# A change to a kernel

A Trainium2 kernel in Tile for eight cores. Each change is traced through the code before it is run; then its result is given, and at the end why.

## The inputs

From the reference program:

~~~python
kernel_name = 'mk_conv_preact_d2_conv_nchw512_r2_0f2770'
~~~

The reference program's inputs, by name, type and shape, before any split over the cores:

~~~text
x: bfloat16 [2, 256, 32, 32]
L0_conv_norm_w: bfloat16 [256]
L0_conv_norm_b: bfloat16 [256]
L0_conv_in_proj_w: bfloat16 [1024, 256]
L0_conv_conv_w: bfloat16 [512, 1, 4]
L0_conv_conv_b: bfloat16 [512]
L0_conv_x_proj_w: bfloat16 [48, 512]
L0_conv_dt_proj_w: bfloat16 [512, 16]
L0_conv_dt_proj_b: bfloat16 [512]
L0_conv_A_log: bfloat16 [512, 16]
L0_conv_D: bfloat16 [512]
L0_conv_out_proj_w: bfloat16 [256, 512]
L1_conv_qkv_w: bfloat16 [768, 256]
L1_conv_dw_w: bfloat16 [768, 1, 5, 5]
L1_conv_pw_w: bfloat16 [96, 8, 8]
L1_conv_proj_w: bfloat16 [256, 512]
L1_conv_bn_gamma: bfloat16 [256]
L1_conv_bn_beta: bfloat16 [256]
L1_conv_bn_mean: bfloat16 [256]
L1_conv_bn_var: bfloat16 [256]
~~~

## The kernel

This version passes the check below.

~~~python
import numpy as np
import ml_dtypes
import concourse.bass as bass
from concourse import mybir
F32 = mybir.dt.float32
BF16 = mybir.dt.bfloat16
ACT = mybir.ActivationFunctionType
ALU = mybir.AluOpType
GROUP = ("core_b", "hbm")
TOKENS = 1024
FRONT = 512
SCAN = [(0, 512), (512, 384), (896, 128)]
BLOCKS = 16
SKEW = 4
POOL_WEIGHS = [{2, 5, 8, 11}, {1, 3, 5, 7, 9, 11, 12}, {2, 4, 6, 8, 10, 12}]
ENGINES = {mybir.EngineType.PE, mybir.EngineType.DVE, mybir.EngineType.Activation, mybir.EngineType.Pool}
def input_shard_spec():
    return {
        "x": ("core_a", None, None, None),
        "L0_conv_conv_w": (GROUP, None, None),
        "L0_conv_conv_b": (GROUP,),
        "L0_conv_x_proj_w": (None, GROUP),
        "L0_conv_dt_proj_w": (GROUP, None),
        "L0_conv_dt_proj_b": (GROUP,),
        "L0_conv_A_log": (GROUP, None),
        "L0_conv_D": (GROUP,),
        "L1_conv_qkv_w": (GROUP, None),
        "L1_conv_dw_w": (GROUP, None, None, None),
        "L1_conv_pw_w": (GROUP, None, None),
    }
def _tables():
    p = np.arange(128)
    ident = np.eye(128)
    gather = (np.arange(248)[None, :] == p[:, None] // 16 + 120).astype(np.float64)
    bd8 = (p[:, None] // 8 == p[None, :] // 8).astype(np.float64)
    hm = (p[:, None] // 8 == np.arange(16)[None, :]).astype(np.float64)
    center = np.concatenate([ident - 1 / 256, np.full((128, 128), -1 / 256)], axis=1)
    fold = (p[:, None] % 64 == np.arange(64)[None, :]).astype(np.float64)
    early = np.concatenate([ident, center, gather, bd8, hm, fold], axis=1).astype(ml_dtypes.bfloat16)
    k = np.arange(96)
    head, part, chan = k // 24, (k % 24) // 8, k % 8
    q = np.arange(128)
    late = []
    for m in range(2):
        for c in range(2):
            want = np.where(q < 64, 1, 2) if m == 0 else np.zeros(128)
            match = (4 * c + head[:, None] == (q[None, :] % 64) // 8) & (part[:, None] == want[None, :])
            late += [match, match & (chan[:, None] == q[None, :] % 8)]
    place = (head[:, None] == np.arange(32)[None, :] // 8) & (chan[:, None] == np.arange(32)[None, :] % 8)
    late = np.concatenate(late + [place], axis=1).astype(ml_dtypes.bfloat16)
    gm = (bd8 / 8192).astype(np.float32)
    rep = np.zeros((8, 128, 128))
    for core in range(8):
        mine = (p // 64 == core // 4)[:, None]
        rep[core] = mine * (p[:, None] % 16 == p[None, :] % 16)
    return early, late, gm, rep.astype(ml_dtypes.bfloat16)
def kernel(tc, ins, outs):
    nc = tc.nc
    early_np, late_np, gm_np, rep_np = _tables()
    tabs = {k: nc.inline_tensor(v, name=k + "_tab") for k, v in [("early", early_np), ("late", late_np), ("gm", gm_np), ("rep", rep_np)]}
    with (
        tc.sbuf_pool(name="per", bufs=1) as per,
        tc.sbuf_pool(name="work", bufs=2) as work,
        tc.psum_pool(name="ps", bufs=2) as psum,
    ):
        dtr = [per.tile([128, FRONT], F32, name=f"dtr{k}") for k in range(2)]
        bcr = [per.tile([128, 2 * FRONT], BF16, name=f"bcr{k}") for k in range(2)]
        yr = [per.tile([128, 8, n], BF16, name=f"yr{k}") for k, (_, n) in enumerate(SCAN)]
        x2r = per.tile([128, 8, 256], BF16, name="x2r")
        attr = per.tile([128, 8, 128], BF16, name="attr")
        finr = per.tile([128, 2, 2, TOKENS], BF16, name="finr")
        landing = dict(dtr=dtr, bcr=bcr, yr=yr, x2r=x2r, attr=attr, finr=finr)
        received = [t[:] for t in dtr + bcr + yr + [x2r, attr, finr]]
        with tc.collective(replica_groups=[list(range(8))], shared_outs=received, sems=len(SCAN) + 6) as cc:
            sems = list(cc.sems)
            def exchange(*pairs, **pattern):
                sem = sems.pop()
                inc = sum(cc.remote_dma_broadcast_einops(dst, src, remote_sem=sem, **pattern) for dst, src in pairs)
                cc.wait_inc(sem, inc, acquire=[dst for dst, _ in pairs])
            with tc.manual_schedule(engines=ENGINES):
                _body(tc, nc, ins, outs[0], tabs, per, work, psum, exchange, **landing)
def _body(tc, nc, ins, out, tabs, per, work, psum, exchange, dtr, bcr, yr, x2r, attr, finr):
    V, S, G, T = nc.vector, nc.scalar, nc.gpsimd, nc.tensor
    def bank(tag, dtype=F32):
        width = 512 if dtype == F32 else 1024
        return psum.tile([128, width], dtype, name="b" + tag, tag=tag, bufs=1 if tag in "yz" else 2)
    xt = [per.tile([128, TOKENS], BF16, name=f"xt{c}") for c in range(2)]
    xsrc = ins["x"][0].rearrange("c h w -> c (h w)")
    nc.sync.dma_start(out=xt[0][:], in_=xsrc[0:128, :])
    S.dma_start(out=xt[1][:], in_=xsrc[128:256, :])
    early = per.tile([128, tabs["early"].shape[1]], BF16, name="early")
    nc.sync.dma_start(out=early[:], in_=tabs["early"][:, :])
    cuts = np.cumsum([0, 128, 256, 248, 128, 16, 64])
    ident, center, gath, bd8, hm, fold = [early[:, a:b] for a, b in zip(cuts[:-1], cuts[1:])]
    rows_a = per.tile([7, 128], BF16, name="rows_a")
    for k, name in enumerate(["norm_w", "norm_b"]):
        G.dma_start(out=rows_a[2 * k : 2 * k + 2, :], in_=ins["L0_conv_" + name][:].rearrange("(c p) -> c p", p=128))
    for k, name in enumerate(["conv_b", "dt_proj_b", "D"]):
        G.dma_start(out=rows_a[4 + k : 5 + k, :], in_=ins["L0_conv_" + name][:].unsqueeze(0))
    cw = per.tile([128, 4], BF16, name="cw")
    G.dma_start(out=cw[:], in_=ins["L0_conv_conv_w"][:, 0, :])
    gm = per.tile([128, 128], F32, name="gm")
    nc.sync.dma_start(out=gm[:], in_=tabs["gm"][:, :])
    pid = nc.sync.partition_id()
    wi = per.tile([128, 2, 256], BF16, name="wi")
    wi_src = ins["L0_conv_in_proj_w"][:, :].rearrange("(s q p) c -> q p s c", s=2, q=4)
    nc.sync.dma_start(out=wi[:], in_=wi_src[bass.ds(pid % 4, 1)].rearrange("a p s c -> (a p) s c"))
    wx = per.tile([48, 128], BF16, name="wx")
    nc.sync.dma_start(out=wx[:], in_=ins["L0_conv_x_proj_w"][:, :])
    rep = per.tile([128, 128], BF16, name="rep")
    nc.sync.dma_start(out=rep[:], in_=tabs["rep"][bass.ds(pid, 1), :, :].rearrange("a p c -> (a p) c"))
    wdt = per.tile([128, 16], BF16, name="wdt")
    nc.sync.dma_start(out=wdt[:], in_=ins["L0_conv_dt_proj_w"][:, :])
    alog = per.tile([16, 128], BF16, name="alog")
    nc.sync.dma_start(out=alog[:], in_=ins["L0_conv_A_log"][:, :].rearrange("(k d) n -> k (d n)", k=16))
    wo = per.tile([128, 2, 512], BF16, name="wo")
    nc.sync.dma_start(out=wo[:], in_=ins["L0_conv_out_proj_w"][:, :].rearrange("(c p) d -> p c d", p=128))
    late = per.tile([96, tabs["late"].shape[1]], BF16, name="late")
    nc.sync.dma_start(out=late[:], in_=tabs["late"][:, :])
    dwn = per.tile([96, 2, 25], BF16, name="dwn")
    pwn = per.tile([96, 2, 8], BF16, name="pwn")
    nc.sync.dma_start(out=dwn[:], in_=ins["L1_conv_dw_w"][:, 0, :, :].rearrange("(c p) a b -> p c (a b)", c=2))
    nc.sync.dma_start(out=pwn[:], in_=ins["L1_conv_pw_w"][:, :, :].rearrange("(c g) o i -> (g o) c i", c=2))
    wq = per.tile([96, 2, 256], BF16, name="wq")
    nc.sync.dma_start(out=wq[:], in_=ins["L1_conv_qkv_w"][:, :].rearrange("(c p) d -> p c d", p=96))
    rows_b = per.tile([8, 128], BF16, name="rows_b")
    for k, name in enumerate(["gamma", "beta", "mean", "var"]):
        nc.sync.dma_start(out=rows_b[2 * k : 2 * k + 2, :], in_=ins["L1_conv_bn_" + name][:].rearrange("(c p) -> c p", p=128))
    wp = per.tile([128, 2, 4, 2, 64], BF16, name="wp")
    for c in range(2):
        for g in range(2):
            nc.sync.dma_start(
                out=wp[:, c, :, g, :],
                in_=ins["L1_conv_proj_w"][128 * c : 128 * c + 128, 256 * g : 256 * g + 256].rearrange("p (j i) -> p j i", j=4))
    eps = per.tile([128, 1], F32, name="eps")
    V.memset(eps[:], 1e-5)
    tiny = per.tile([128, 1], F32, name="tiny")
    V.memset(tiny[:], 1e-15)
    half = per.tile([128, 8], F32, name="half")
    V.memset(half[:], -0.5)
    ones = per.tile([128, 1], BF16, name="ones")
    V.memset(ones[:], 1.0 / 256.0)
    blank = per.tile([128, 512], BF16, name="blank")
    V.memset(blank[:], 0.0)
    xin = per.tile([128, TOKENS + 4], BF16, name="xin")
    V.memset(xin[:, 0:4], 0.0)
    warm = per.tile([128, 2], F32, name="warm")
    S.activation(warm[:, 0:1], eps[:], ACT.Abs_reciprocal_sqrt, bias=eps[:])
    grp = T.snap(T.partition_id() // 4)
    def heat(n, tag="z"):
        t = bank(tag)
        for _ in range(n):
            T.matmul(t[:], blank[:, 0:128], blank[:], start=True, stop=True)
    def put(t, views):
        col = 0
        for v in views:
            rows, width = v.shape[0], v.free_size()
            T.transpose(t[0:width, col : col + rows], v, ident[0:rows, 0:rows])
            col += rows
    def inverse_std(dst, var, table):
        if table:
            S.activation(dst, var, ACT.Abs_reciprocal_sqrt, bias=eps[:])
        else:
            V.tensor_scalar(var, var, 0.0, 1e-5, ALU.max, ALU.add)
            G.tensor_tensor(dst, var, half[:, 0 : var.free_size()], ALU.pow)
    def group_scale(parts, name):
        g = bank("g")
        for k, st in enumerate(parts):
            T.matmul(g[:, 0:4], gm[:], st, start=(k == 0), stop=(k == len(parts) - 1))
        var = per.tile([128, 2], F32, name=name + "v")
        mean = per.tile([128, 2], F32, name=name + "m")
        V.tensor_copy(mean[:], g[:, 0:2])
        V.tensor_tensor(var[:], mean[:], mean[:], ALU.mult)
        V.tensor_tensor(var[:], g[:, 2:4], var[:], ALU.subtract)
        scale = per.tile([128, 2], F32, name=name + "s")
        inverse_std(scale[:], var[:], True)
        shift = per.tile([128, 2], F32, name=name + "t")
        V.scalar_tensor_tensor(shift[:], mean[:], -1.0, scale[:], ALU.mult, ALU.mult)
        return scale, shift
    def token_stats(src, sq, n):
        nb = n // 128
        st = bank("g")
        for w, pair in enumerate([src, sq]):
            for b in range(nb):
                for c in range(2):
                    T.matmul(st[:, nb * w + b : nb * w + b + 1], pair[c][:, 128 * b : 128 * b + 128], ones[:], start=(c == 0), stop=(c == 1))
        return st
    def token_scale(st, n, table, dst):
        nb = n // 128
        var = work.tile([128, 4], F32, name="lnv")
        V.tensor_copy(var[:, 0:nb], st[:, 0:nb])
        yield
        V.tensor_tensor(var[:, 0:nb], var[:, 0:nb], var[:, 0:nb], ALU.mult)
        yield
        V.tensor_tensor(var[:, 0:nb], st[:, nb : 2 * nb], var[:, 0:nb], ALU.subtract)
        inverse_std(dst, var[:, 0:nb], table)
    def run(*steps):
        live = list(steps)
        while live:
            live = [g for g in live if next(g, live) is not live]
    def spread(cols, n):
        bc = bank("g")
        for b in range(n // 128):
            T.matmul(bc[:, 128 * b : 128 * b + 128], cols[:, b : b + 1].to_broadcast([128, 128]), ident, start=True, stop=True)
        return bc
    def centered(src, mats, n, tags):
        res = [bank(tag) for tag in tags]
        for o in range(2):
            for c in range(2):
                T.matmul(res[o][:, 0:n], mats(o, c), src[c], start=(c == 0), stop=(c == 1))
        return res
    img = [per.tile([128, 36, 36], BF16, name=f"img{m}") for m in range(2)]
    vT = per.tile([128, 8, 130], BF16, name="vT")
    taps = [per.tile([128, 25, 32], BF16, name=f"taps{m}") for m in range(2)]
    bnf = per.tile([128, 4, 2], F32, name="bnf")
    small = {}
    for m in range(2):
        G.memset(img[m][:], 0.0)
    G.memset(vT[:, :, 128:130], 1.0)
    heat(7)
    xg = [per.tile([128, TOKENS], BF16, name=f"xg{c}") for c in range(2)]
    xc = per.tile([128, TOKENS], BF16, name="xc")
    sz = per.tile([128, TOKENS], BF16, name="sz")
    st1 = per.tile([128, 4], F32, name="st1")
    for c in range(2):
        V.tensor_scalar(xg[c][:], xt[c][:], 1.0, 0.0, ALU.mult, ALU.add, accum_out=st1[:, c : c + 1])
        S.activation((xc if c == 0 else sz)[:], xt[c][:], ACT.Square, accum_out=st1[:, 2 + c : 3 + c])
    s1, t1 = group_scale([st1[:]], "g1")
    heat(3)
    t = bank("y", BF16)
    put(t, [rows_a[:]])
    vec = per.tile([128, 7], F32, name="vec")
    vecb = per.tile([128, 7], BF16, name="vecb")
    S.copy(vecb[:], t[:, 0:7])
    S.copy(vec[:], t[:, 0:7])
    tw = bank("dt")
    for c in range(2):
        T.matmul(tw[:, 128 * c : 128 * c + 128], vecb[:, c : c + 1].to_broadcast([128, 128]), ident, start=True, stop=True)
    wrow = per.tile([128, 2, 128], BF16, name="wrow")
    S.copy(wrow[:].rearrange("p a b -> p (a b)"), tw[:, 0:256])
    cmat = per.tile([128, 2, 2, 128], BF16, name="cmat")
    for o in range(2):
        for c in range(2):
            G.tensor_tensor(cmat[:, o, c, :], wrow[:, o, :], center[:, 0:128] if o == c else center[:, 128:256], ALU.mult)
    bounds = per.tile([128, 2, 2], F32, name="bounds")
    G.tensor_scalar(bounds[:, 0, :], vec[:, 2:4], -1.0, -10.0, ALU.mult, ALU.add)
    G.tensor_scalar(bounds[:, 1, :], vec[:, 2:4], -1.0, 10.0, ALU.mult, ALU.add)
    wiT = per.tile([128, 4, 128], BF16, name="wiT")
    t = bank("y", BF16)
    put(t, [wi[:, s, 128 * c : 128 * c + 128] for s in range(2) for c in range(2)])
    S.copy(wiT[:].rearrange("p a b -> p (a b)"), t[:, 0:512])
    cdiag = per.tile([128, 5, 128], BF16, name="cdiag")
    cwf = per.tile([128, 4], F32, name="cwf")
    G.tensor_copy(cwf[:], cw[:])
    for k in range(4):
        G.tensor_scalar(cdiag[:, k, :], ident, cwf[:, k : k + 1], None, ALU.mult)
    bin_ = per.tile([128, 2], F32, name="bin")
    wxT = per.tile([128, 48], BF16, name="wxT")
    dtp = [per.tile([16, FRONT], F32, name=f"dtp{k}") for k in range(2)]
    bcp = [per.tile([16, 2, FRONT], BF16, name=f"bcp{k}") for k in range(2)]
    fr = [slice(FRONT * k, FRONT * k + FRONT) for k in range(2)]
    sq, pu, pz, st, bc, xl = {}, {}, {}, {}, {}, {}
    def apply_group(k):
        for c in range(2):
            V.tensor_scalar(xg[c][:, fr[k]], xt[c][:, fr[k]], s1[:, c : c + 1], t1[:, c : c + 1], ALU.mult, ALU.add)
        for c in range(2):
            V.tensor_scalar(xg[c][:, fr[k]], xg[c][:, fr[k]], 10.0, -10.0, ALU.min, ALU.max)
    def square(k):
        sq[k] = [work.tile([128, FRONT], BF16, name="sq", bufs=4) for _ in range(2)]
        for c in range(2):
            S.activation(sq[k][c][:], xg[c][:, fr[k]], ACT.Square)
    def stats(k):
        st[k] = token_stats([xg[c][:, fr[k]] for c in range(2)], [q[:] for q in sq[k]], FRONT)
    def normalize(k):
        xl[k] = []
        for o in range(2):
            v = work.tile([128, FRONT], BF16, name=f"xl{o}")
            xl[k].append(v)
            V.tensor_tensor(v[:], pu[k][o][:], rrow[k][:], ALU.mult)
            yield
            V.tensor_scalar(v[:], v[:], bounds[:, 0, o : o + 1], bounds[:, 1, o : o + 1], ALU.max, ALU.min)
            yield
    rrow = {}
    def row(k):
        bc = spread(invb[k], FRONT)
        rrow[k] = work.tile([128, FRONT], BF16, name="rrow")
        S.copy(rrow[k][:], bc[:])
    def in_proj(k, s):
        for c in range(2):
            T.matmul(pz[k][s][:], wiT[:, 2 * s + c, :], xl[k][c][:], start=(c == 0), stop=(c == 1))
    def causal_conv(k, tag):
        pc = bank(tag)
        for j in range(4):
            T.matmul(pc[:], cdiag[:, j, :], xin[:, 1 + fr[k].start + j : 1 + fr[k].stop + j], start=(j == 0), stop=(j == 3))
        return pc
    def x_proj(k):
        pd = [bank(tag) for tag in "yzg"]
        for w in range(3):
            T.matmul(pd[w][0:16, :], wxT[:, 16 * w : 16 * w + 16], xc[:, fr[k]], start=True, stop=True)
        return pd
    def send_front(k):
        exchange((dtr[k][:], dtp[k][:]), (bcr[k][:], bcp[k][:].rearrange("p a f -> p (a f)")), repeat="R p f -> S (R p) f")
    invb = [per.tile([128, 4], BF16, name=f"invb{k}") for k in range(2)]
    apply_group(0)
    square(0)
    apply_group(1)
    heat(3)
    stats(0)
    pu[0] = centered([xg[c][:, fr[0]] for c in range(2)], lambda o, c: cmat[:, o, c, :], FRONT, ["dx", "dx"])
    run(token_scale(st[0], FRONT, True, invb[0][:]))
    sq[1] = [work.tile([128, FRONT], BF16, name="sq", bufs=4) for _ in range(2)]
    for c in range(2):
        V.tensor_tensor(sq[1][c][:], xg[c][:, fr[1]], xg[c][:, fr[1]], ALU.mult)
    row(0)
    t = bank("y")
    for s in range(2):
        for c in range(2):
            T.matmul(t[:, s : s + 1], wiT[:, 2 * s + c, :], vecb[:, 2 + c : 3 + c], start=(c == 0), stop=(c == 1))
    V.tensor_copy(bin_[:], t[:, 0:2])
    t = bank("y", BF16)
    put(t, [wx[:]])
    V.tensor_copy(wxT[:], t[:, 0:48])
    stats(1)
    pu[1] = centered([xg[c][:, fr[1]] for c in range(2)], lambda o, c: cmat[:, o, c, :], FRONT, ["dt", "dt"])
    S.activation(warm[:, 1:2], rrow[0][:, 0:1], ACT.Silu)
    run(token_scale(st[1], FRONT, False, invb[1][:]), normalize(0))
    sel = per.tile([128, 128, 16], BF16, name="sel")
    G.tensor_copy(sel[:], ident.unsqueeze(2).to_broadcast([128, 128, 16]))
    wdr = per.tile([128, 8, 16], BF16, name="wdr")
    G.tensor_copy(wdr[:], wdt[:].unsqueeze(1).to_broadcast([128, 8, 16]))
    G.tensor_scalar(cdiag[:, 4, :], ident, vec[:, 6:7], None, ALU.mult)
    masked = [per.tile([96, 2, 16, 8], BF16, name=f"pwm{m}") for m in range(2)]
    tap_lhs = [[late[:, 256 * (2 * m + c) : 256 * (2 * m + c) + 256] for c in range(2)] for m in range(2)]
    for m in range(2):
        for c in range(2):
            G.tensor_tensor(masked[m][:, c], pwn[:, c].unsqueeze(1).to_broadcast([96, 16, 8]), tap_lhs[m][c][:, 0:128].rearrange("p (a b) -> p a b", b=8), ALU.mult)
    heat(2)
    row(1)
    pz[0] = [bank("dx") for _ in range(2)]
    in_proj(0, 0)
    V.tensor_scalar(xin[:, 4 : 4 + FRONT], pz[0][0][:], bin_[:, 0:1], None, ALU.add)
    in_proj(0, 1)
    pc = causal_conv(0, "y")
    S.activation(xc[:, fr[0]], pc[:], ACT.Silu, bias=vec[:, 4:5])
    run(normalize(1))
    pz[1] = [bank("dt") for _ in range(2)]
    pd = x_proj(0)
    S.copy(dtp[0][:], pd[0][0:16, :])
    V.tensor_copy(bcp[0][:, 0, :], pd[1][0:16, :])
    S.copy(bcp[0][:, 1, :], pd[2][0:16, :])
    send_front(0)
    in_proj(1, 0)
    V.tensor_scalar(xin[:, 4 + FRONT : 4 + 2 * FRONT], pz[1][0][:], bin_[:, 0:1], None, ALU.add)
    in_proj(1, 1)
    S.activation(sz[:, fr[0]], pz[0][1][:], ACT.Silu, bias=bin_[:, 1:2])
    own = per.tile([128, 1], F32, name="own")
    V.tensor_reduce(own[:], rep[:, 0:16], mybir.AxisListType.X, ALU.add)
    t = bank("g", BF16)
    put(t, [wdr[:].rearrange("p a b -> p (a b)"), alog[:]])
    wdT = per.tile([128, 128], F32, name="wdT")
    V.tensor_scalar(wdT[:], t[:, 0:128], own[:], None, ALU.mult)
    nega = per.tile([128, 16], F32, name="nega")
    V.tensor_scalar(nega[:], t[:, 128:144], 82.5, None, ALU.min)
    pc = causal_conv(1, "z")
    S.activation(xc[:, fr[1]], pc[:], ACT.Silu, bias=vec[:, 4:5])
    S.activation(sz[:, fr[1]], pz[1][1][:], ACT.Silu, bias=bin_[:, 1:2])
    S.activation(warm[:, 1:2], sz[:, TOKENS - 1 :], ACT.Softplus)
    for m in range(2):
        pt = bank("g")
        for c in range(2):
            T.matmul(pt[:, 0:32], masked[m][:, c].rearrange("p a b -> p (a b)"), late[:, 1024:1056], start=(c == 0), stop=(c == 1))
        for c in range(2):
            T.matmul(pt[:, 32:57], tap_lhs[m][c][:, 128:256], dwn[:, c, :], start=(c == 0), stop=(c == 1))
        small[m] = per.tile([128, 57], BF16, name=f"taps{m}s")
        V.tensor_copy(small[m][:], pt[:, 0:57])
    def make_taps(m):
        G.tensor_tensor(taps[m][:], small[m][:, 0:32].unsqueeze(1).to_broadcast([128, 25, 32]), small[m][:, 32:57].unsqueeze(2).to_broadcast([128, 25, 32]), ALU.mult)
    woT = per.tile([128, 4, 256], BF16, name="woT")
    wqT = per.tile([128, 2, 192], BF16, name="wqT")
    wqq = per.tile([128, 2, 128], BF16, name="wqq")
    wpT = per.tile([128, 4, 256], BF16, name="wpT")
    bns = per.tile([128, 2, 2], F32, name="bns")
    def late_weights():
        for dst, src in [(woT, lambda c, j: wo[:, c, 128 * j : 128 * j + 128]), (wpT, lambda c, j: wp[:, c, j].rearrange("p g i -> p (g i)"))]:
            for c in range(2):
                t = bank("g", BF16)
                put(t, [src(c, j) for j in range(4)])
                yield
                S.copy(dst[:, :, 128 * c : 128 * c + 128], t[:, 0:512].rearrange("p (j o) -> p j o", j=4))
        for c in range(2):
            t = bank("g", BF16)
            put(t, [wq[:, r, 128 * c : 128 * c + 128] for r in range(2)])
            yield
            src = t[:, 0:192].rearrange("p (h s i) -> p s h i", h=8, s=3)
            for s in range(2):
                S.copy(wqT[:, c, 64 * s : 64 * s + 64].rearrange("p (h i) -> p h i", h=8), src[:, s + 1])
                S.copy(wqq[:, c, 64 * s : 64 * s + 64].rearrange("p (h i) -> p h i", h=8), src[:, 0])
        t = bank("g", BF16)
        put(t, [rows_b[:]])
        yield
        S.copy(bnf[:].rearrange("p a b -> p (a b)"), t[:, 0:8])
    dt = per.tile([128, TOKENS], BF16, name="dt")
    dtx = per.tile([128, TOKENS], BF16, name="dtx")
    brep = per.tile([128, TOKENS], BF16, name="brep")
    crep = per.tile([128, TOKENS], BF16, name="crep")
    def spread_bc(k):
        pr = [bank("g") for _ in range(2)]
        for w in range(2):
            T.matmul(pr[w][:], rep[:], bcr[k][:, w * FRONT : w * FRONT + FRONT], start=True, stop=True)
        return pr
    def steps_dt(k):
        pdt = bank("dt")
        T.matmul(pdt[:], wdT[:], dtr[k][:], start=True, stop=True)
        S.activation(dt[:, fr[k]], pdt[:], ACT.Softplus, bias=vec[:, 5:6])
    selw = sel[:].rearrange("p a b -> p (a b)")
    yg = per.tile([128, TOKENS], BF16, name="yg")
    x2 = per.tile([128, 8, 256], BF16, name="x2")
    st2 = per.tile([128, len(SCAN), 4], F32, name="st2")
    oc = [per.tile([128, TOKENS], BF16, name=f"oc{c}") for c in range(2)]
    last = len(SCAN) - 1
    def hold():
        for _ in range(0 if done_exp else 3):
            yield
    def layer_tail(k):
        lo, n = SCAN[k]
        ch, nb = slice(lo, lo + n), n // 128
        sq = []
        for c in range(2):
            po = bank("g")
            for j in range(4):
                T.matmul(po[:, 0:n], woT[:, j, 128 * c : 128 * c + 128], yr[k][:, bass.ds(grp * 4 + j, 1), :].rearrange("p a f -> p (a f)"), start=(j == 0), stop=(j == 3))
            yield
            V.tensor_scalar(oc[c][:, ch], po[:, 0:n], 10.0, -10.0, ALU.min, ALU.max)
        yield
        yield from hold()
        for c in range(2):
            q = work.tile([128, 512], BF16, name="sq", bufs=4)
            S.activation(q[:, 0:n], oc[c][:, ch], ACT.Square)
            sq.append(q[:, 0:n])
        yield
        st = token_stats([oc[c][:, ch] for c in range(2)], sq, n)
        yield
        inv = work.tile([128, 4], BF16, name="lni")
        run(token_scale(st, n, bool(done_exp), inv[:, 0:nb]))
        yield
        yield from hold()
        bc = spread(inv, n)
        r = work.tile([128, 512], BF16, name="rrow")
        S.copy(r[:, 0:n], bc[:, 0:n])
        yield
        mid = centered([oc[c][:, ch] for c in range(2)], lambda o, c: center[:, 0:128] if o == c else center[:, 128:256], n, ["g", "g"])
        yield
        o2 = [work.tile([128, 512], BF16, name=f"xl{c}") for c in range(2)]
        for c in range(2):
            V.tensor_tensor(o2[c][:, 0:n], mid[c][:, 0:n], r[:, 0:n], ALU.mult)
            if n > 256:
                yield
        for c in range(2):
            x2v = x2[:, lo // 128 : lo // 128 + nb, 128 * c : 128 * c + 128]
            V.tensor_scalar(o2[c][:, 0:n], o2[c][:, 0:n], -10.0, None, ALU.max)
            V.scalar_tensor_tensor(
                x2v, o2[c][:, 0:n].rearrange("p (s f) -> p s f", f=128), 10.0, xt[c][:, ch].rearrange("p (s f) -> p s f", f=128),
                ALU.min, ALU.add, accum_out=st2[:, k, c : c + 1])
            if n > 256:
                yield
        yield from hold()
        for c in range(2):
            x2v = x2[:, lo // 128 : lo // 128 + nb, 128 * c : 128 * c + 128]
            q = work.tile([128, 4, 128], BF16, name="sq2")
            S.activation(q[:, 0:nb, :], x2v, ACT.Square, accum_out=st2[:, k, 2 + c : 3 + c])
    blocks = [(k, i) for k in range(len(SCAN)) for i in range(BLOCKS)]
    hs = {(k, i): per.tile([128, SCAN[k][1]], BF16, name=f"h{k}_{i}") for k, i in blocks if k < 2}
    for k, i in blocks[2 * BLOCKS :]:
        hs[k, i] = hs[k - 2, i][:, 0 : SCAN[k][1]]
    py, aa, bs, ws = {}, {}, {}, {}
    def feed_b(k, i, direct=False):
        lo, n = SCAN[k]
        p2 = bank("dx")
        T.matmul(p2[:, 0:n], selw[:, 128 * i : 128 * i + 128], dtx[:, lo : lo + n], start=True, stop=True)
        b = work.tile([128, 512], BF16, name="bb", bufs=SKEW + 2)
        if direct:
            V.tensor_tensor(b[:, 0:n], p2[:, 0:n], brep[:, lo : lo + n], ALU.mult)
        else:
            u = work.tile([128, 512], BF16, name="u", bufs=SKEW + 1)
            S.copy(u[:, 0:n], p2[:, 0:n])
            G.tensor_tensor(b[:, 0:n], u[:, 0:n], brep[:, lo : lo + n], ALU.mult)
        bs[k, i] = b
    def feed_a(k, i):
        lo, n = SCAN[k]
        p1 = bank("dt")
        T.matmul(p1[:, 0:n], selw[:, 128 * i : 128 * i + 128], dt[:, lo : lo + n], start=True, stop=True)
        a = work.tile([128, 512], F32, name="a", bufs=SKEW + 2)
        S.activation(a[:, 0:n], p1[:, 0:n], ACT.Exp, scale=nega[:, i : i + 1])
        aa[k, i] = a
    def scan(k, i):
        n = SCAN[k][1]
        a, b = aa[k, i], bs.pop((k, i))
        init = 0.0 if k == 0 else hs[k - 1, i][:, SCAN[k - 1][1] - 1 :]
        V.tensor_tensor_scan(hs[k, i][:], a[:, 0:n], b[:, 0:n], init, ALU.mult, ALU.add)
    def weigh(k, i):
        lo, n = SCAN[k]
        w = work.tile([128, 512], BF16, name="w", bufs=5)
        (G if i in POOL_WEIGHS[k] else V).tensor_tensor(w[:, 0:n], hs[k, i][:], crep[:, lo : lo + n], ALU.mult)
        ws[k, i] = w
    def gather(k, i):
        lo, n = SCAN[k]
        if i == 0:
            py[k] = bank("yz"[k % 2])
        T.matmul(py[k][:, 0:n], gath[:, 120 - 8 * i : 248 - 8 * i], ws.pop((k, i))[:, 0:n], start=(i == 0), stop=False)
        if i == BLOCKS - 1:
            T.matmul(py[k][:, 0:n], cdiag[:, 4, :], xc[:, lo : lo + n], start=False, stop=True)
    def gate(k):
        lo, n = SCAN[k]
        V.tensor_tensor(yg[:, lo : lo + n], py[k][:, 0:n], sz[:, lo : lo + n], ALU.mult)
        exchange((yr[k][:], yg[:, lo : lo + n]), repeat="R p f -> S p R f")
    weights = late_weights()
    tails, due, done_exp = {}, {}, []
    make_taps(0)
    make_taps(1)
    steps_dt(0)
    pr = spread_bc(0)
    V.tensor_copy(brep[:, fr[0]], pr[0][:])
    S.activation(nega[:], nega[:], ACT.Exp)
    pd = x_proj(1)
    V.tensor_copy(dtp[1][:], pd[0][0:16, :])
    V.tensor_tensor(dtx[:, fr[0]], dt[:, fr[0]], xc[:, fr[0]], ALU.mult)
    V.tensor_scalar(nega[:], nega[:], -1.0, None, ALU.mult)
    for i in range(2):
        feed_b(0, i, True)
    V.tensor_copy(crep[:, fr[0]], pr[1][:])
    total = len(blocks) + SKEW + 1
    for step in range(total):
        at = lambda d: blocks[step - d] if 0 <= step - d < len(blocks) else None
        if at(0):
            if step >= 2:
                feed_b(*at(0))
            feed_a(*at(0))
            if at(0) == blocks[-1]:
                S.activation(warm[:, 0:1], aa[blocks[-1]][:, 0:1], ACT.Abs_reciprocal_sqrt, bias=eps[:])
                done_exp.append(True)
        if at(SKEW):
            scan(*at(SKEW))
        if at(SKEW + 1) and at(SKEW + 1)[1] < BLOCKS - 1:
            weigh(*at(SKEW + 1))
        if at(SKEW) and at(SKEW)[1] == BLOCKS - 1:
            weigh(*at(SKEW))
        for d in [SKEW + 3, SKEW + 2, SKEW + 1]:
            if at(d) and (at(d)[1] < BLOCKS - 2 if d == SKEW + 3 else at(d)[1] == BLOCKS - 3 + (SKEW + 3 - d) and at(SKEW + 1)[1] == BLOCKS - 1):
                gather(*at(d))
        if at(SKEW + 1) and at(SKEW + 1)[1] == BLOCKS - 1:
            k = at(SKEW + 1)[0]
            gate(k)
            if k < last:
                tails[k], due[k] = layer_tail(k), step + [6, 100][k]
        if step == 2:
            S.copy(bcp[1][:, 0, :], pd[1][0:16, :])
        if step == 3:
            S.copy(bcp[1][:, 1, :], pd[2][0:16, :])
            send_front(1)
        if step == 8:
            pr = spread_bc(1)
            S.copy(brep[:, fr[1]], pr[0][:])
            S.copy(crep[:, fr[1]], pr[1][:])
        if step == 12:
            steps_dt(1)
        if step == 15:
            V.tensor_tensor(dtx[:, fr[1]], dt[:, fr[1]], xc[:, fr[1]], ALU.mult)
        if step > 17:
            next(weights, None)
        for k in tails:
            if step >= due[k]:
                next(tails[k], None)
    for _ in weights:
        pass
    for k in range(last - 1):
        run(tails[k])
    for _ in range(4):
        next(tails[last - 1], None)
    run(tails[last - 1], layer_tail(last))
    G.tensor_scalar(bns[:, 0, :], bnf[:, 3, :], 1e-5, None, ALU.add)
    G.tensor_tensor(bns[:, 0, :], bns[:, 0, :], half[:, 0:2], ALU.pow)
    G.tensor_tensor(bns[:, 0, :], bns[:, 0, :], bnf[:, 0, :], ALU.mult)
    G.tensor_tensor(bns[:, 1, :], bnf[:, 2, :], bns[:, 0, :], ALU.mult)
    G.tensor_tensor(bns[:, 1, :], bnf[:, 1, :], bns[:, 1, :], ALU.subtract)
    exchange((x2r[:], x2[:]), rearrange="R p S f -> S p R f")
    s2, t2 = group_scale([st2[:, k, :] for k in range(len(SCAN))], "g2")
    heat(4, "z")
    xn = xg
    for k in range(2):
        for c in range(2):
            dst = xn[c][:, 512 * k : 512 * k + 512].rearrange("p (s f) -> p s f", f=128)
            src = x2[:, 4 * k : 4 * k + 4, 128 * c : 128 * c + 128]
            if k + c == 2:
                S.activation(dst, src, ACT.Identity, bias=t2[:, c : c + 1], scale=s2[:, c : c + 1])
            else:
                V.tensor_scalar(dst, src, s2[:, c : c + 1], t2[:, c : c + 1], ALU.mult, ALU.add)
    qall = dtx
    kT = per.tile([128, 8, 128], BF16, name="kT")
    def project(m, w, tag):
        for k in range(2):
            pq = bank(tag)
            for c in range(2):
                T.matmul(pq[:], w[:, c, 0:128], xn[c][:, 512 * k : 512 * k + 512], start=(c == 0), stop=(c == 1))
            dst = img[m][:, 2 + 16 * k : 18 + 16 * k, 2:34]
            src = pq[:].rearrange("p (a b) -> p a b", a=16)
            if k == 0:
                S.copy(dst, src)
            else:
                V.tensor_copy(dst, src)
            if m == 1:
                S.activation(qall[0:64, 512 * k : 512 * k + 512], pq[0:64, :], ACT.Relu)
    def conv(image, banks):
        for step in range(13):
            for r, m in image.items():
                for c in range(4):
                    tap = 2 * step + c // 2
                    if tap >= 25:
                        continue
                    dy, dx = divmod(tap, 5)
                    y0 = 16 * (c % 2) + dy
                    T.matmul(
                        banks[r][32 * c : 32 * c + 32, :].rearrange("p (a b) -> p a b", a=16),
                        taps[m][32 * r : 32 * r + 32, tap, :],
                        img[m][32 * r : 32 * r + 32, y0 : y0 + 16, dx : dx + 32],
                        start=(step == 0), stop=(tap >= 23), tile_position=(32 * r, 32 * c),
                    )
            yield step
    def evacuate(banks, name):
        parts = []
        for r, b in enumerate(banks):
            part = per.tile([128, 512], BF16, name=f"part{name}{r}")
            if r % 2:
                S.copy(part[:], b[:])
            else:
                V.tensor_copy(part[:], b[:])
            parts.append(part)
        return parts
    def turn(parts, tag):
        pk = bank(tag)
        for r in range(2):
            for b in range(4):
                col = 128 * b + 64 * r
                T.matmul(pk[:, col : col + 64], parts[r][:, 128 * b : 128 * b + 128], fold, start=True, stop=True)
        return pk[:].rearrange("p (b r z i) -> p z b r i", b=4, r=2, z=2)
    def lanes(t, z):
        return t[:, 4 * z : 4 * z + 4, 64:128].rearrange("p b (r i) -> p b r i", r=2)
    def agg_query(k):
        pa = bank("dt")
        for r in range(2):
            T.matmul(pa[64 + 32 * r : 96 + 32 * r, :], fold[:, 32 * k : 32 * k + 32], pq[r][:], start=True, stop=True, tile_position=(0, 64 + 32 * r))
        dst = qall[64:128, 512 * k : 512 * k + 512]
        if k == 0:
            V.tensor_scalar(dst, pa[64:128, :], 0.0, None, ALU.max)
        else:
            S.activation(dst, pa[64:128, :], ACT.Relu)
    project(0, wqT, "dx")
    project(1, wqq, "dt")
    for k in range(2):
        pk = bank("g")
        for b in range(4):
            for c in range(2):
                T.matmul(pk[:, 128 * b : 128 * b + 128], xn[c][:, 128 * (4 * k + b) : 128 * (4 * k + b) + 128], wqT[:, c, 0:128], start=(c == 0), stop=(c == 1))
        pv = pk[:].rearrange("p (b c) -> p b c", b=4)
        V.tensor_scalar(kT[:, 4 * k : 4 * k + 4, 0:64], pv[:, :, 0:64], 0.0, None, ALU.max)
        S.copy(vT[:, 4 * k : 4 * k + 4, 0:64], pv[:, :, 64:128])
    bx = [bank(tag) for tag in ["dx", "dx", "dt", "dt"]]
    for _ in conv({0: 0, 1: 0, 2: 1, 3: 1}, bx):
        pass
    pk_ = evacuate(bx[0:2], "k")
    pq = evacuate(bx[2:4], "q")
    bv = {r: bank("g") for r in [2, 3]}
    for step in conv({2: 0, 3: 0}, bv):
        if step == 6:
            pv = turn(pk_, "y")
            for z in range(2):
                V.tensor_scalar(lanes(kT, z), pv[:, z], 0.0, None, ALU.max)
        if step == 10:
            agg_query(0)
    pv_ = evacuate([bv[2], bv[3]], "v")
    agg_query(1)
    pks = bank("z")
    for b in range(8):
        T.matmul(pks[:, 0:2], kT[:, b, :], vT[:, b, 128:130], start=(b == 0), stop=(b == 7))
    ks = per.tile([128, 1], F32, name="ks")
    V.tensor_copy(ks[:], pks[:, 0:1])
    ksm = per.tile([128, 128], BF16, name="ksm")
    V.tensor_scalar(ksm[:], bd8, ks[:], None, ALU.mult)
    pv = turn(pv_, "y")
    S.copy(lanes(vT, 0), pv[:, 0])
    S.copy(lanes(vT, 1), pv[:, 1])
    att = xc
    pden, pn, root = [], [], []
    for k in range(2):
        pden.append(bank("dx"))
        T.matmul(pden[k][:], ksm[:], qall[:, 512 * k : 512 * k + 512], start=True, stop=True)
    pvk = bank("z")
    for b in range(8):
        T.matmul(pvk[:, 0:128], kT[:, b, :], vT[:, b, 0:128], start=(b == 0), stop=(b == 7))
    vk = per.tile([128, 128], BF16, name="vk")
    V.tensor_tensor(vk[:], pvk[:, 0:128], bd8, ALU.mult)
    for k in range(2):
        pn.append(bank("dt"))
        T.matmul(pn[k][:], vk[:], qall[:, 512 * k : 512 * k + 512], start=True, stop=True)
    for k in range(2):
        root.append(work.tile([128, 512], F32, name="root"))
        S.activation(root[k][:], pden[k][:], ACT.Abs_reciprocal_sqrt, bias=tiny[:])
        S.activation(root[k][:], root[k][:], ACT.Square)
        V.tensor_tensor(att[:, 512 * k : 512 * k + 512], pn[k][:], root[k][:], ALU.mult)
    xb = per.tile([128, 2, 2, 128], BF16, name="xb")
    exchange((attr[:], att[:].rearrange("p (s f) -> p s f", s=8)), rearrange="R p S f -> S p R f")
    for b in range(2):
        for c in range(2):
            V.tensor_scalar(xb[:, b, c, :], x2r[:, 4 * b, 128 * c : 128 * c + 128], bns[:, 1, c : c + 1], None, ALU.add)
    heat(8, "dx")
    fin = per.tile([128, 2, 2, 128], BF16, name="fin")
    for b in range(2):
        pf = bank("g")
        for c in range(2):
            for j in range(4):
                T.matmul(pf[:, 128 * c : 128 * c + 128], wpT[:, j, 128 * c : 128 * c + 128], attr[:, 4 * b + j, :], start=(j == 0), stop=(j == 3))
        for c in range(2):
            V.scalar_tensor_tensor(fin[:, b, c, :], pf[:, 128 * c : 128 * c + 128], bns[:, 0, c : c + 1], xb[:, b, c, :], ALU.mult, ALU.add)
        exchange((finr[:, b], fin[:, b]), repeat="R p c f -> S p c (R f)")
    for b in range(2):
        for c in range(2):
            nc.sync.dma_start(out=out[b, 128 * c : 128 * c + 128].rearrange("c h w -> c (h w)"), in_=finr[:, b, c, :])
~~~

## The check

Each version is built for the chip and then run in the instruction-level simulator with its race detector on. The run must end, and the outputs must be finite and agree with the reference within bounds. A version can fail by a data race, a semaphore race, a deadlock, NaN or inf, wrong values, a read of memory that it has not written, or a refusal by the build. The simulator fills memory that was never written with NaN and refuses most reads of bytes that still belong to an earlier tile. Tile gives a tile its slot at its first write; tiles of one tag take their slots in the order in which the code first writes them, while other ready work may be reordered; a deadlock over slots is found when the kernel is built.

## Change 1, to the kernel above

~~~diff
--- before.py
+++ after.py
@@ -138,6 +138,8 @@
     V.memset(tiny[:], 1e-15)
     half = per.tile([128, 8], F32, name="half")
     V.memset(half[:], -0.5)
+    euler = per.tile([128, 16], F32, name="euler")
+    V.memset(euler[:], float(np.e))
     ones = per.tile([128, 1], BF16, name="ones")
     V.memset(ones[:], 1.0 / 256.0)
     blank = per.tile([128, 512], BF16, name="blank")
@@ -323,7 +325,7 @@
     stats(1)
     pu[1] = centered([xg[c][:, fr[1]] for c in range(2)], lambda o, c: cmat[:, o, c, :], FRONT, ["dt", "dt"])
     S.activation(warm[:, 1:2], rrow[0][:, 0:1], ACT.Silu)
-    run(token_scale(st[1], FRONT, False, invb[1][:]), normalize(0))
+    run(normalize(0), token_scale(st[1], FRONT, False, invb[1][:]))
     sel = per.tile([128, 128, 16], BF16, name="sel")
     G.tensor_copy(sel[:], ident.unsqueeze(2).to_broadcast([128, 128, 16]))
     wdr = per.tile([128, 8, 16], BF16, name="wdr")
@@ -335,11 +337,11 @@
         for c in range(2):
             G.tensor_tensor(masked[m][:, c], pwn[:, c].unsqueeze(1).to_broadcast([96, 16, 8]), tap_lhs[m][c][:, 0:128].rearrange("p (a b) -> p a b", b=8), ALU.mult)
     heat(2)
-    row(1)
     pz[0] = [bank("dx") for _ in range(2)]
     in_proj(0, 0)
     V.tensor_scalar(xin[:, 4 : 4 + FRONT], pz[0][0][:], bin_[:, 0:1], None, ALU.add)
     in_proj(0, 1)
+    row(1)
     pc = causal_conv(0, "y")
     S.activation(xc[:, fr[0]], pc[:], ACT.Silu, bias=vec[:, 4:5])
     run(normalize(1))
@@ -352,7 +354,8 @@
     in_proj(1, 0)
     V.tensor_scalar(xin[:, 4 + FRONT : 4 + 2 * FRONT], pz[1][0][:], bin_[:, 0:1], None, ALU.add)
     in_proj(1, 1)
-    S.activation(sz[:, fr[0]], pz[0][1][:], ACT.Silu, bias=bin_[:, 1:2])
+    for k in range(2):
+        S.activation(sz[:, fr[k]], pz[k][1][:], ACT.Silu, bias=bin_[:, 1:2])
     own = per.tile([128, 1], F32, name="own")
     V.tensor_reduce(own[:], rep[:, 0:16], mybir.AxisListType.X, ALU.add)
     t = bank("g", BF16)
@@ -361,10 +364,11 @@
     V.tensor_scalar(wdT[:], t[:, 0:128], own[:], None, ALU.mult)
     nega = per.tile([128, 16], F32, name="nega")
     V.tensor_scalar(nega[:], t[:, 128:144], 82.5, None, ALU.min)
+    G.tensor_tensor(nega[:], euler[:], nega[:], ALU.pow)
+    G.tensor_scalar(nega[:], nega[:], -1.0, None, ALU.mult)
     pc = causal_conv(1, "z")
     S.activation(xc[:, fr[1]], pc[:], ACT.Silu, bias=vec[:, 4:5])
-    S.activation(sz[:, fr[1]], pz[1][1][:], ACT.Silu, bias=bin_[:, 1:2])
-    S.activation(warm[:, 1:2], sz[:, TOKENS - 1 :], ACT.Softplus)
+    S.activation(warm[:, 1:2], xc[:, TOKENS - 1 :], ACT.Softplus)
     for m in range(2):
         pt = bank("g")
         for c in range(2):
@@ -412,6 +416,7 @@
         pdt = bank("dt")
         T.matmul(pdt[:], wdT[:], dtr[k][:], start=True, stop=True)
         S.activation(dt[:, fr[k]], pdt[:], ACT.Softplus, bias=vec[:, 5:6])
+    S.activation(warm[:, 1:2], dt[:, fr[k].start : fr[k].start + 1], ACT.Exp)
     selw = sel[:].rearrange("p a b -> p (a b)")
     yg = per.tile([128, TOKENS], BF16, name="yg")
     x2 = per.tile([128, 8, 256], BF16, name="x2")
@@ -520,11 +525,9 @@
     steps_dt(0)
     pr = spread_bc(0)
     V.tensor_copy(brep[:, fr[0]], pr[0][:])
-    S.activation(nega[:], nega[:], ACT.Exp)
     pd = x_proj(1)
     V.tensor_copy(dtp[1][:], pd[0][0:16, :])
     V.tensor_tensor(dtx[:, fr[0]], dt[:, fr[0]], xc[:, fr[0]], ALU.mult)
-    V.tensor_scalar(nega[:], nega[:], -1.0, None, ALU.mult)
     for i in range(2):
         feed_b(0, i, True)
     V.tensor_copy(crep[:, fr[0]], pr[1][:])
~~~

### Trace

1. The diff, hunk by hunk.
 - Hunk 1 adds `euler`, [128,16] F32 in `per`, memset to e on the Vector engine.
 - Hunk 2 swaps the order of the two generators in `run(...)`: `normalize(0)` first, `token_scale(st[1], ...)` second. It touches `lnv`, `invb[1]`, `xl[0]`, `pu[0]` and `rrow[0]`.
 - Hunk 3 moves `row(1)` from before `pz[0]` to after `in_proj(0, 1)`. It touches tag "g", `invb[1]` and `rrow[1]`.
 - Hunk 4 puts both `sz` Silu activations into `for k in range(2)`, reading `pz[0][1]` (dx) and `pz[1][1]` (dt).
 - Hunk 5 computes `nega` by two GpSimd instructions, removes the later `sz` activation and makes the Softplus warm-up read `xc[:, TOKENS - 1 :]`.
 - Hunk 6 adds a line `S.activation(warm[:, 1:2], dt[:, fr[k].start : fr[k].start + 1], ACT.Exp)` after the body of `steps_dt`.
 - Hunk 7 removes the ScalarE Exp and the Vector negate of `nega`.

2. Hunk 1. `euler` grows each partition by 64 bytes plus padding, which is small. Its writer `V.memset(euler[:], float(np.e))` comes ahead of its only reader, the `pow` in hunk 5. F32 is legal in SBUF for a memset. Nothing further hangs on it.

3. Hunk 2. Does the swap make either generator read something not yet written? `normalize(0)` reads `pu[0]` (two "dx" banks), `rrow[0]` and `bounds`. `row(0)` wrote `rrow[0]` earlier, and `centered(...)` wrote `pu[0]`.
 `token_scale` reads `st[1]`, written by `stats(1)`. With the round robin, trip 1 emits the multiply into `xl0` and then the copy into `lnv`; trip 2 emits the clamp and then the square; trip 3 emits the multiply into `xl1`, then the subtract and `inverse_std`; trip 4 emits the last clamp.
 `invb[1]` is written by GpSimd `pow` in trip 3, before `row(1)` in the code. The generators share no tile, so only the interleaving of Vector work differs.

4. Hunk 3. Could moving `row(1)` start a slot cycle? `spread` takes `bank("g")`. The "g" sequence there is `stats(0)`, `row(0)`, `stats(1)`, `row(1)`, then `x_proj(0)`, and no other "g" bank is asked for between the old and new place.
 The slot for `row(1)` is the one `row(0)` held, already read by `S.copy(rrow[0]...)`. The lines it now follows use "dx": both `pz[0]` banks reuse those of `pu[0]`, whose last reads are in `normalize(0)`, emitted before. `run(normalize(1))` comes after `row(1)` and finds `rrow[1]` defined. The move closes.

5. Hunk 4. `in_proj(1, 1)` writes `pz[1][1]` just above the loop, so the k = 1 trip has its producer. `sz[:, fr[1]]` formerly held the dump of a Square on the same tile, a tracked write. The later `gate(k)` still reads `sz` after this. Releasing `pz[1][1]` earlier only helps what asks for "dt" banks later. One side effect: this loop runs in the body of `_body`, so the name `k` is left at 1.

6. Hunk 5. `G.tensor_tensor(nega[:], euler[:], nega[:], ALU.pow)` has two SBUF F32 operands of [128,16] and no PSUM operand, so the rule that GpSimd cannot access PSUM is kept. `inverse_std` already runs `pow` on this engine with tensor base and tensor exponent.
 The base is e and the exponent `nega`, capped at 82.5, so the result is at most about 6.7e35 and finite in F32. The negation follows in place. The Vector `min` wrote `nega` before, and each in-place element is read before it is replaced at the same address, so no shifted overlap arises. Value: -e^A, what the removed lines gave.
 The new warm-up source `xc[:, TOKENS - 1 :]` is column 1023, [128,1], written by `S.activation(xc[:, fr[1]], ...)` on the line before. This hunk closes.

7. Hunk 6. Is the new line inside `steps_dt` or after it? The body lines `pdt = bank("dt")`, `T.matmul(pdt[:], ...)` and `S.activation(dt[:, fr[k]], ...)` stand at eight spaces. The added line stands at four, the level of `def steps_dt(k):` and of `selw = ...`. So it is a statement of `_body`, run once, when the definition has just been passed.

8. Which `k` does it take? Of the `for k` statements of `_body` itself, the last before it is `for k in range(2)` from hunk 4. The loops that follow use `m` and `c`; the `k` in `spread_bc` and `steps_dt` is a parameter, and comprehensions keep their own. So k = 1 and `fr[1].start` = 512. No NameError arises: the instruction reads `dt[:, 512:513]`, [128,1] BF16, and writes `warm[:, 1:2]`.

9. Who writes `dt[:, 512:513]` before? `dt = per.tile([128, TOKENS], BF16, name="dt")` is made a few lines above, with no memset. Its only writer is `S.activation(dt[:, fr[k]], pdt[:], ACT.Softplus, ...)` inside `steps_dt`.
 The first call is `steps_dt(0)`, after `make_taps(1)`, and writes columns 0 to 511. Columns 512 to 1023 are written by `steps_dt(1)` at `step == 12` of the main loop. Both calls follow the added line in program order.
 Could the dependency tracker place the read after a writer? A read is ordered behind writers traced before it, and there is none; the later Softplus becomes a write-after-read against it. The read therefore comes first on every schedule.

10. What does that read meet? The tile gets its slot at its first write, and none has happened, so the bytes have no owner with data. The simulator fills unwritten memory with NaN, and a read of it is one the check fails. `warm` is only a scratch target and reaches no output, so NaN would not travel on; the fault is the read itself.

11. Hunk 7, briefly. The removed Exp and negate have their replacement in hunk 5, ahead of the first `feed_a`, whose `scale=nega[:, i : i + 1]` is tracked. With the intended warm-up misplaced, the table loads would change, with no effect on values.

12. Weighing. Steps 2 to 6 and 11 leave no fault. Steps 7 to 10 leave one that is certain on every schedule: the ScalarE Exp reads `dt[:, 512:513]` before any instruction has written `dt`. The forecast is a failure by a read of memory never written. How the builder reacts to a tile read without a slot is not in the printed lines; a refusal in the build would be the second possibility.

Verdict before the run: it reads memory that it has not written, or goes out of bounds (chance of passing: 3 in 100).

### Result

The version read memory that it had not written, or went out of bounds.

~~~text
concourse.bass_interp.WorkerFailure: Worker process crashed during simulation: 1 (exit code 1), 2 (exit code 1), 3 (exit code 1), 4 (exit code 1), 5 (exit code 1), 6 (exit code 1), 7 (exit code 1), 8 (exit code 1)
Worker 1 raised RuntimeError: Attempt to read data for sbuf tensor dt_464 (id: 99) accessed memory that's uninitialized
(The other workers' errors are in this exception's `raised`, and on stderr.)
~~~

## Trying a fix

Steps 7 to 10 of the trace found this fault. The message's `dt_464` is the tile `dt`, read uninitialized by the added ScalarE Exp at `dt[:, 512:513]`, outside `steps_dt`. The repair must place that warm-up behind the Softplus inside `steps_dt`, where `k` is the parameter and the column was just written.

~~~diff
--- before.py
+++ after.py
@@ -417,5 +417,5 @@
         T.matmul(pdt[:], wdT[:], dtr[k][:], start=True, stop=True)
         S.activation(dt[:, fr[k]], pdt[:], ACT.Softplus, bias=vec[:, 5:6])
-    S.activation(warm[:, 1:2], dt[:, fr[k].start : fr[k].start + 1], ACT.Exp)
+        S.activation(warm[:, 1:2], dt[:, fr[k].start : fr[k].start + 1], ACT.Exp)
     selw = sel[:].rearrange("p a b -> p (a b)")
     yg = per.tile([128, TOKENS], BF16, name="yg")
~~~

Indented into `steps_dt`, the Exp reads column 0 or 512 right after the Softplus that wrote it, so the unwritten read is gone. The patch adds no tile and no bank. The remaining risk lies in what the crash hid: the GpSimd `pow` for `nega` with base e, the moved `row(1)`, and the merged `sz` loop. The trace's steps 3 to 6 hold for these, so a pass is likely. Chance of passing: 88 in 100.

The patched version passed the check.

The run confirms that the misplaced warm-up was the only fault the check met; the patched version was not run on a chip. The patch cures the fault: the read now follows its writer. "The repair must place that warm-up behind the Softplus inside `steps_dt`" is too strong: a line after the call `steps_dt(0)` that reads one of columns 0 to 511 would also do. The chosen place runs the warm-up twice, once per call.

## Why change 1 failed

The rule that decides the case is that most instructions, this ScalarE Exp among them, may not read memory before it is written. It comes from the check and the message; the order comes from the code. Before the change, the readers of `dt`, the `dtx` multiplies and `feed_a`, followed the `steps_dt` call for their columns.

On a chip (not run) the stale value would reach only `warm`, which nothing reads, so by the code outputs would not change: only the checker objects.

The trace in hindsight. The forecast was right, and steps 7 to 9 decided it. Recounted: `fr[1].start` is 512, e^82.5 is about 6.7e35, and the "g" and "dx" orders and the round-robin trips hold. The result settles step 12's doubt about a refusal in the build: the workers crashed during simulation, so the program was built. The patched version keeps the hunks closed in steps 2 to 6 and 11, which supports those closures together and in the simulator only. Step 12 left the builder's reaction open as unprinted instead of guessing.

To carry over. When a change adds a read, even one whose result nobody uses, check that a write of the very columns it reads is issued before it. Defining a nested function issues nothing, so beside one check the new line's indentation, which `k` it takes, and where the function is called.
